# A change to a kernel

A Trainium2 kernel in Tile for eight cores. Each change is traced through the code before it is run; then its result is given, and at the end why.

## The inputs

From the reference program:

~~~python
kernel_name = 'mk_metaformer_d1_conv_nchw256_95ed28'
~~~

The reference program's inputs, by name, type and shape, before any split over the cores:

~~~text
x: bfloat16 [1, 256, 96, 96]
L0_conv_Wq: bfloat16 [256, 256]
L0_conv_bq: bfloat16 [256]
L0_conv_Wk: bfloat16 [256, 256]
L0_conv_bk: bfloat16 [256]
L0_conv_Wv: bfloat16 [256, 256]
L0_conv_bv: bfloat16 [256]
L0_ffn_attention_mask: bfloat16 [8, 1, 1, 4096]
L0_ffn_wr: bfloat16 [256, 1]
L0_ffn_br: bfloat16 [1]
L0_ffn_w1: bfloat16 [256, 1024]
L0_ffn_b1: bfloat16 [1024]
L0_ffn_w2: bfloat16 [1024, 256]
L0_ffn_b2: bfloat16 [256]
~~~

## The kernel

This version passes the check below.

~~~python
import contextlib
import numpy as np
import ml_dtypes
from concourse import mybir, bass
from concourse.libnrt import PhysicalAddress, get_fabric
from concourse.replica_groups import logical_to_physical_core_id
BF = mybir.dt.bfloat16
F32 = mybir.dt.float32
F16 = mybir.dt.float16
ALU = mybir.AluOpType
ACTF = mybir.ActivationFunctionType
AX = mybir.AxisListType
ET = mybir.EngineType
C, H, W = 256, 96, 96
NT = 1152
KSEL = 4607
NF = 23
def input_shard_spec():
    return {}
def _freqs():
    paired = [(0, 0), (0, 1), (1, 0), (1, 1), (1, -1)]
    single = [(-2, l) for l in (-2, -1, 0, 1)] + [(k, -2) for k in (-1, 0, 1)]
    return paired, single
def _bases():
    paired, single = _freqs()
    ana = np.zeros((8, 9, 128, NF), np.float64)
    syn = np.zeros((8, NF, 2, NT), np.float64)
    for r in range(8):
        rows = [4 * r + np.arange(4), 32 + 2 * r + np.arange(2), 48 + 2 * r + np.arange(2), 64 + 2 * r + np.arange(2), 80 + 2 * r + np.arange(2)]
        h = np.repeat(np.concatenate(rows), 96)
        w = np.tile(np.arange(96), 12)
        j = 0
        for (k, l) in paired + single:
            th = 2 * np.pi * ((k * h + l * w) % 96) / 96.0
            cs, sn = np.cos(th), np.sin(th)
            is_single = (k, l) in single
            m = 1.0 if (is_single or (k, l) == (0, 0)) else 2.0
            ana[r, :, :, j] = cs.reshape(9, 128)
            syn[r, j, 0] = m * cs
            if is_single:
                syn[r, j, 1] = sn
            j += 1
            if (k, l) == (0, 0):
                continue
            ana[r, :, :, j] = sn.reshape(9, 128)
            syn[r, j, 0] = m * sn
            if is_single:
                syn[r, j, 1] = -cs
            j += 1
        assert j == NF
    b = ml_dtypes.bfloat16
    return ana.transpose(0, 2, 1, 3).astype(b).copy(), syn.astype(b).copy()
def _search_tables():
    u = np.array([2.0 ** (max(p >> 2, 1) - 25) for p in range(125)])
    lowp = np.array([0.0] + list(np.cumsum(256 * u[:124])))
    tab = np.zeros((128, 10), np.float32)
    tab[:, 0], tab[:, 1] = 3e38, -3e38
    for p in range(124):
        below = u[max(p - 1, 0)]
        tab[p, 0] = lowp[p] - below / 2
        tab[p, 1] = -lowp[p + 1] - u[p + 1] / 2
        tab[p, 2] = 256 * below
        tab[p, 3] = u[p] - below
        if p < 123:
            tab[p, 4] = -256 * u[p + 1]
            tab[p, 5] = u[p + 1] - u[p]
    tab[0, 6], tab[0, 7] = -256 * u[0], u[0]
    for c in range(2):
        tab[:, 8 + c] = 2 * np.arange(128) + c - 0.25
    return tab
def _root_of(arm):
    base = arm.logical - arm.logical % 8
    z = PhysicalAddress.from_phys(logical_to_physical_core_id(base, arm.node_id_4), node_id=arm.node_id_4)
    mask = get_fabric().get_dma_mask(arm.pa.rid, int(arm.pa.se_id), z.rid, int(z.se_id))
    return z, mask
def kernel(tc, ins, outs):
    nc = tc.nc
    x, out = ins["x"], outs[0]
    pre, ffn = "L0_conv_", "L0_ffn_"
    v, a, g, pe = nc.vector, nc.scalar, nc.gpsimd, nc.tensor
    ana_np, syn_np = _bases()
    ana_d = nc.inline_tensor(ana_np, name="ana_basis")
    syn_d = nc.inline_tensor(syn_np, name="syn_basis")
    tab_d = nc.inline_tensor(_search_tables(), name="search")
    id_d = nc.inline_tensor(np.eye(128).astype(ml_dtypes.bfloat16), name="ident")
    with (
        tc.sbuf_pool(name="sb", bufs=1) as sb,
        tc.sbuf_pool(name="wk", bufs=3) as wk,
        tc.psum_pool(name="psC", bufs=1) as psC,
        tc.tile_pool(name="dr", bufs=1, space=bass.MemoryType.DRAM) as dr,
        tc.manual_schedule(engines={ET.PE, ET.Activation, ET.DVE, ET.Pool, ET.SP}),
    ):
        stack = contextlib.ExitStack()
        upper = contextlib.ExitStack()
        psA = stack.enter_context(tc.psum_pool(name="psA", bufs=2))
        psB = upper.enter_context(tc.psum_pool(name="psB", bufs=3))
        def pA(name="pa"):
            return psA.tile([128, 2, 512], F32, name=name, tag="A")
        def fill(ap, n):
            for _ in range(n):
                pe.matmul(ap, ones[:], ones[:, 0:1].to_broadcast([128, ap.shape[-1]]), start=True, stop=True)
        def pB(shape, dt=F32, name="pb"):
            return psB.tile(shape, dt, name=name, tag="B")
        def pC(shape, dt=F32, name="pc"):
            return psC.tile(shape, dt, name=name, tag="C")
        def recip_b(dst, src):
            with nc.allow_low_precision(reason="the factor multiplies bf16 data"):
                v.reciprocal(dst, src)
        ident = sb.tile([128, 128], BF, name="ident")
        a.dma_start(out=ident[:], in_=id_d[:])
        wv_n = sb.tile([128, 2, 256], BF, name="wv_n")
        wq_n = sb.tile([128, 2, 256], BF, name="wq_n")
        ones = sb.tile([128, 128], BF, name="ones")
        v.memset(ones[:], 1.0)
        mcol = sb.tile([128, 1], BF, name="mcol")
        v.memset(mcol[:], 1.0 / 256)
        bq_p = sb.tile([1, 261], BF, name="bq_p")
        bq3 = sb.tile([128, 768], BF, name="bq3")
        g.memset(bq3[:], 0.0)
        g.memset(bq3[32:33, :], 1.0)
        fc = sb.tile([128, 128], BF, name="fc")
        g.memset(fc[:], 0.0)
        cmo = sb.tile([128, 128], BF, name="cmo")
        v.memset(cmo[:], -1.0 / 256)
        warm = sb.tile([128, 1], F32, name="warm")
        a.activation(warm[:], ones[:, 0:1], ACTF.Sqrt)
        xc = sb.tile([128, 2, 3, 384], BF, name="xc")
        xv = x[0].rearrange("(q p) (t h) w -> p q t (h w)", p=128, t=3)
        ana = sb.tile([128, 9, NF], BF, name="ana")
        syn = [sb.tile([128, 2, 3, 384], BF, name=f"syn{q}") for q in range(2)]
        v.memset(syn[0][:], 0.0)
        g.memset(syn[1][:], 0.0)
        for arm in tc.SwitchCoreId([ET.SP], n=128):
            r = arm.logical % 8
            nc.sync.dma_start(out=xc[:, :, 0, :], in_=xv[:, :, 0, r * 384:(r + 1) * 384])
            for t in range(1, 3):
                for q in range(2):
                    nc.sync.dma_start(out=xc[:, q, t, :].rearrange("p (i w) -> p i w", i=2), in_=xv[:, q, t, :].rearrange("p (i o) -> p i o", i=2)[:, :, r * 192:(r + 1) * 192])
        nc.sync.dma_start(out=wv_n[:], in_=ins[pre + "Wv"].rearrange("(q p) c -> p q c", p=128))
        nc.sync.dma_start(out=wq_n[:], in_=ins[pre + "Wq"].rearrange("(q p) c -> p q c", p=128))
        for arm in tc.SwitchCoreId([ET.SP], n=128):
            r = arm.logical % 8
            nc.sync.dma_start(out=ana[:], in_=ana_d[r])
            for q in range(2):
                nc.sync.dma_start(out=syn[q][q * NF:(q + 1) * NF], in_=syn_d[r].rearrange("p j (t f) -> p j t f", t=3))
        nc.sync.dma_start(out=bq_p[0:1, 3:259], in_=ins[pre + "bq"].rearrange("(o n) -> o n", o=1))
        rows = sb.tile([14, 128], BF, name="rows")
        nc.sync.dma_start(out=rows[0:8, :], in_=ins[ffn + "b1"].rearrange("(m p) -> m p", p=128))
        nc.sync.dma_start(out=rows[8:10, :], in_=ins[ffn + "b2"].rearrange("(m p) -> m p", p=128))
        nc.sync.dma_start(out=rows[10:12, :], in_=ins[ffn + "wr"].rearrange("(m p) o -> m (p o)", p=128))
        nc.sync.dma_start(out=rows[12:14, :], in_=ins[pre + "bv"].rearrange("(m p) -> m p", p=128))
        w1 = sb.tile([128, 2, 1024], BF, name="w1")
        nc.sync.dma_start(out=w1[:], in_=ins[ffn + "w1"].rearrange("(q p) n -> p q n", p=128))
        br_b = sb.tile([128, 1], BF, name="br_b")
        nc.sync.dma_start(out=br_b[:], in_=ins[ffn + "br"].rearrange("(o n) -> o n", o=1).to_broadcast([128, 1]))
        tab = sb.tile([128, 10], F32, name="tab")
        nc.sync.dma_start(out=tab[:], in_=tab_d[:])
        w2 = sb.tile([128, 8, 256], BF, name="w2")
        nc.sync.dma_start(out=w2[:], in_=ins[ffn + "w2"].rearrange("(m p) n -> p m n", p=128))
        mmall = sb.tile([128, 8, 2, 4], F32, name="mmall")
        fall = sb.tile([128, 8, 2, NF], F16, name="fall")
        call = [sb.tile([128, 8, 4 if i == 0 else 2], F32, name=f"call{i}") for i in range(2)]
        big = [sb.tile([128, 7, 384], BF, name=f"big{n}") for n in range(2)]
        big += [sb.tile([128, 8, 192], BF, name=f"big{n}") for n in range(2, 10)]
        with tc.collective(
            replica_groups=[list(range(8))],
            shared_outs=[mmall[:], fall[:], *[c_[:] for c_ in call], *[b_[:] for b_ in big]],
            sems=20,
        ) as cc:
            sems = cc.sems
            cmd = sb.tile([128, 128], BF, name="cmd")
            v.tensor_scalar(cmd[:], ident[:], -1.0 / 256, None, ALU.add)
            identh = sb.tile([128, 128], F16, name="identh")
            v.tensor_copy(identh[:], ident[:])
            fill(psA.tile([128, 512], F32, name="pwm", tag="A")[:], 6)
            def transposes(src):
                pt = psA.tile([128, 2, 256], BF, name="pt", tag="A")
                for qc in range(2):
                    for qo in range(2):
                        pe.transpose(pt[:, qc, qo * 128:(qo + 1) * 128], src[:, qo, qc * 128:(qc + 1) * 128], ident[:])
                return pt
            def filler(n):
                fill(psA.tile([128, 512], F32, name="pwm", tag="A")[:], n)
            wqt = sb.tile([128, 2, 261], BF, name="wqt")
            wvt = sb.tile([128, 2, 256], BF, name="wvt")
            wvc = sb.tile([128, 2, 256], BF, name="wvc")
            def center(dst, srcs, halves=(0, 1)):
                for qo in halves:
                    for qi in range(2):
                        pe.matmul(dst(qo), (cmd if qo == qi else cmo)[:], srcs(qi), start=(qi == 0), stop=(qi == 1))
            mm = sb.tile([128, 2, 4], F32, name="mm")
            aab = sb.tile([128, 2, 3, 384], F16, name="aab")
            st1 = sb.tile([128, 9, 2], F32, name="st1")
            m2 = sb.tile([128, 9], F32, name="m2")
            rstd1 = sb.tile([128, 9], BF, name="rstd1")
            rb = sb.tile([128, 3, 384], BF, name="rb")
            xn = sb.tile([128, 2, 3, 384], BF, name="xn")
            xsq = [wk.tile([128, 2, 384], BF, name="xsq") for _ in range(3)]
            ax0 = sb.tile([128, 2, 384], BF, name="ax0")
            ax12 = [sb.tile([128, 2, 384], BF, name=f"ax12{q}") for q in range(2)]
            pst = pC([128, 9, 2], name="pst")
            prb = [None] * 3
            xms = {}
            def xm_half(t, q):
                xms[t, q] = pB([128, 384], name="xm") if (t, q) in ((0, 1), (2, 1)) else psA.tile([128, 384], F32, name="xm", tag="A")
                center(lambda _: xms[t, q][:], lambda qi: xc[:, qi, t, :], (q,))
            def xm_abs(t, q):
                a.activation((ax0[:, q] if t == 0 else ax12[q][:, t - 1, :]), xms[t, q][:], ACTF.Abs)
            def sums(t):
                for j in range(3):
                    for k, s_ in enumerate((xc[:, :, t, :], xsq[t][:])):
                        for qi in range(2):
                            pe.matmul(pst[:, 3 * t + j, k:k + 1], s_[:, qi, j * 128:(j + 1) * 128], mcol[:], start=(qi == 0), stop=(qi == 1))
            def var(sl, i):
                if i == 0:
                    v.tensor_copy(st1[:, sl, 0], pst[:, sl, 0])
                elif i == 1:
                    v.tensor_tensor(m2[:, sl], st1[:, sl, 0], st1[:, sl, 0], ALU.mult)
                else:
                    v.scalar_tensor_tensor(m2[:, sl], pst[:, sl, 1], 1e-6, m2[:, sl], ALU.add, ALU.subtract)
            def inv_sqrt(dst, src):
                v.reciprocal(src, src)
                a.activation(dst, src, ACTF.Sqrt)
            def bcast(col, dst, idx):
                for n, i in enumerate(idx):
                    pe.transpose(dst[:, n * 128:(n + 1) * 128], col[:, i:i + 1].to_broadcast([128, 128]), ident[:])
            def rstd_rows(t):
                prb[t] = pB([128, 384], BF, name="prb")
                bcast(rstd1, prb[t], [3 * t + j for j in range(3)])
            def extremes(src, n, q, k):
                s_ = wk.tile([128, 768], F16, name="scr")
                dst = s_[:, 0:384] if len(src.shape) == 2 else s_[:].rearrange("p (t f) -> p t f", t=2)
                if k == 0:
                    v.tensor_scalar(dst, src, 1.0 / 255, 0.0, ALU.mult, ALU.max, accum_out=mm[:, n, q:q + 1])
                else:
                    v.tensor_scalar(dst, src, -1.0, -60000.0, ALU.mult, ALU.max, accum_out=mm[:, n, 2 + q:3 + q])
            def scaled0(q):
                v.tensor_tensor(aab[:, q, 0, :], ax0[:, q, :], prb0[:], ALU.mult)
            def scaled12(q):
                v.tensor_tensor(aab[:, q, 1:3, :], ax12[q][:], prb12[:], ALU.mult)
            vc = sb.tile([128, 2, 3, 384], BF, name="vc")
            def value(t, halves=(0, 1)):
                for qo in halves:
                    late = (t, qo) == (2, 1)
                    pv = pB([128, 384], name="pv")
                    for qi in range(2):
                        pe.matmul(pv[:], wvc[:, qi, qo * 128:(qo + 1) * 128], xn[:, qi, t, :], start=(qi == 0), stop=(qi == 1))
                    if late:
                        v.tensor_scalar(vc[:, qo, t, :], pv[:], cols[:, 12 + qo:13 + qo], None, ALU.add)
                    else:
                        a.activation(vc[:, qo, t, :], pv[:], ACTF.Identity, bias=cols[:, 12 + qo:13 + qo])
            w1c = sb.tile([128, 2, 1024], BF, name="w1c")
            s0_, s12 = slice(0, 3), slice(3, 9)
            v.tensor_tensor(xsq[0][:], xc[:, :, 0, :], xc[:, :, 0, :], ALU.mult)
            v.tensor_tensor(xsq[1][:], xc[:, :, 1, :], xc[:, :, 1, :], ALU.mult)
            xm_half(0, 0)
            xm_abs(0, 0)
            sums(0)
            xm_half(0, 1)
            for i in range(3):
                var(s0_, i)
            inv_sqrt(rstd1[:, s0_], m2[:, s0_])
            xm_abs(0, 1)
            v.tensor_tensor(xsq[2][:], xc[:, :, 2, :], xc[:, :, 2, :], ALU.mult)
            sums(1)
            xm_half(1, 0)
            xm_abs(1, 0)
            rstd_rows(0)
            prb0 = prb[0]
            sums(2)
            rstd_rows(0)
            a.copy(rb[:, 0, :], prb[0][:])
            xm_half(1, 1)
            xm_abs(1, 1)
            g.tensor_tensor(xn[:, :, 0, :], xc[:, :, 0, :], rb[:, 0:1, :].to_broadcast([128, 2, 384]), ALU.mult)
            scaled0(0)
            var(s12, 0)
            scaled0(1)
            var(s12, 1)
            extremes(aab[:, 0, 0, :], 0, 0, 0)
            var(s12, 2)
            inv_sqrt(rstd1[:, s12], m2[:, s12])
            for q in range(2):
                xm_half(2, q)
                xm_abs(2, q)
            extremes(aab[:, 0, 0, :], 0, 0, 1)
            extremes(aab[:, 1, 0, :], 0, 1, 0)
            extremes(aab[:, 1, 0, :], 0, 1, 1)
            def rows12():
                p_ = pB([128, 2, 384], BF, name="prb12")
                for t in range(2):
                    bcast(rstd1, p_[:, t, :], [3 * (t + 1) + j for j in range(3)])
                return p_
            prb12 = rows12()
            pt_v = transposes(wv_n)
            a.copy(wvt[:], pt_v[:])
            pw = psA.tile([128, 14], BF, name="pw", tag="A")
            pe.transpose(pw[:], rows[:], ident[0:14, 0:14])
            cols = sb.tile([128, 14], F32, name="cols")
            a.copy(cols[:], pw[:])
            prb12b = rows12()
            a.copy(rb[:, 1:3, :], prb12b[:])
            scaled12(0)
            pair = []
            for op in (ALU.max, ALU.min):
                pair.append(wk.tile([128, 384], F16, name="pair"))
                i16 = mybir.dt.int16
                g.tensor_tensor(pair[-1][:].bitcast(i16), aab[:, 0, 1, :].bitcast(i16), aab[:, 0, 2, :].bitcast(i16), op)
            scaled12(1)
            extremes(aab[:, 1, 1:3, :], 1, 1, 0)
            extremes(aab[:, 1, 1:3, :], 1, 1, 1)
            extremes(pair[0][:], 1, 0, 0)
            extremes(pair[1][:], 1, 0, 1)
            pv_ = psA.tile([128, 2, 256], F32, name="pvc", tag="A")
            center(lambda q: pv_[:, q, :], lambda q: wvt[:, q, :])
            a.copy(wvc[:], pv_[:])
            pt_q = transposes(wq_n)
            a.copy(wqt[:, :, 3:259], pt_q[:])
            pw1s = []
            def w1_center(k, qs):
                p1 = pA("pw1")
                pw1s.append(p1)
                center(lambda q: p1[:, q, :], lambda q: w1[:, q, k * 512:(k + 1) * 512], qs)
            for q in range(2):
                value(0, (q,))
                w1_center(0, (q,))
                if q == 0:
                    a.copy(w1c[:, 0, 0:512], pw1s[0][:, 0, :])
            w1_center(1, (0, 1))
            floor_b = sb.tile([128, 1], F32, name="floor_b")
            g.memset(floor_b[:], -1025.0)
            i0 = cc.remote_dma_broadcast_einops(mmall[:].rearrange("p r t k -> p r (t k)"), mm[:].rearrange("p t k -> p (t k)"), remote_sem=sems[0], repeat="R p f -> S p R f")
            cc.wait_inc(sems[0], i0, acquire=[mmall[:]])
            def normalised(t, e):
                e.tensor_tensor(xn[:, :, t, :], xc[:, :, t, :], rb[:, t:t + 1, :].to_broadcast([128, 2, 384]), ALU.mult)
            normalised(1, g)
            g.tensor_copy(bq_p[0:1, 0:3], bq_p[0:1, 256:259])
            g.tensor_copy(bq_p[0:1, 259:261], bq_p[0:1, 3:5])
            normalised(2, g)
            for t, o0 in enumerate((3, 0, 5)):
                g.tensor_copy(bq3[0:1, t * 256:(t + 1) * 256], bq_p[0:1, o0:o0 + 256])
            g.tensor_copy(wqt[:, :, 0:3], wqt[:, :, 256:259])
            g.tensor_copy(wqt[:, :, 259:261], wqt[:, :, 3:5])
            wrb = sb.tile([128, 2], BF, name="wrb")
            g.tensor_copy(wrb[:], cols[:, 10:12])
            mx = sb.tile([128, 4], F32, name="mx")
            v.tensor_reduce(mx[:], mmall[:].rearrange("p r t k -> p k (r t)"), axis=AX.X, op=ALU.max)
            sc = sb.tile([128, 2], F32, name="sc")
            bi = sb.tile([128, 2], F32, name="bi")
            den = sb.tile([128, 2], F32, name="den")
            v.scalar_tensor_tensor(den[:], mx[:, 2:4], 1.0 / 255, mx[:, 0:2], ALU.mult, ALU.add)
            v.reciprocal(sc[:], den[:])
            for q in range(2):
                v.tensor_scalar(bi[:, q:q + 1], mx[:, 2 + q:3 + q], sc[:, q:q + 1], 1024.5 + 1.0 / 4096, ALU.mult, ALU.add)
            qh = sb.tile([128, 2, 3, 384], F16, name="qh")
            qt = sb.tile([128, 6, 256], BF, name="qt")
            qt2 = [sb.tile([128, 3, 128], BF, name=f"qt2{q}") for q in range(2)]
            pq = [None] * 3
            def quant(t):
                for q in range(2):
                    if t == 2:
                        a.activation(qh[:, q, t, :], aab[:, q, t, :], ACTF.Identity, scale=sc[:, q:q + 1], bias=bi[:, q:q + 1])
                    else:
                        v.tensor_scalar(qh[:, q, t, :], aab[:, q, t, :], sc[:, q:q + 1], bi[:, q:q + 1], ALU.mult, ALU.add)
                if t == 2:
                    pq[t] = [pf_([128, 3, 128], F16, name="pq") for pf_ in (pB, pC)]
                else:
                    p_ = pB([128, 3, 256], F16, name="pq")
                    pq[t] = [p_[:, :, 0:128], p_[:, :, 128:256], p_]
                for q in range(2):
                    for j in range(3):
                        pe.transpose(pq[t][q][:, j, :], qh[:, q, t, j * 128:(j + 1) * 128], identh[:])
            def unbias(t):
                if t == 2:
                    a.activation(qt2[0][:], pq[t][0][:], ACTF.Identity, bias=floor_b[:])
                    v.tensor_scalar(qt2[1][:], pq[t][1][:], -1025.0, None, ALU.add)
                else:
                    v.tensor_scalar(qt[:, 3 * t:3 * t + 3, :], pq[t][2][:], -1025.0, None, ALU.add)
            def dft(t):
                for i in range(3 * t, 3 * t + 3):
                    for q in range(2):
                        pe.matmul(pf[:, q, 0:NF], (qt2[q][:, i - 6, :] if t == 2 else qt[:, i, q * 128:(q + 1) * 128]), ana[:, i, :], start=(i == 0), stop=(i == 8))
            for t in range(3):
                quant(t)
            a.copy(w1c[:, 1, 0:512], pw1s[1][:, 1, :])
            pf = pA("pf")
            for t in range(3):
                unbias(t)
                dft(t)
            a.copy(w1c[:, :, 512:1024], pw1s[2][:])
            fl = sb.tile([128, 2, NF], F16, name="fl")
            v.tensor_scalar(fl[:], pf[:, :, 0:NF], 1.0 / 16, None, ALU.mult)
            i1 = cc.remote_dma_broadcast_einops(fall[:].rearrange("p r q f -> p r (q f)"), fl[:].rearrange("p q f -> p (q f)"), remote_sem=sems[1], repeat="R p f -> S p R f")
            cc.wait_inc(sems[1], i1, acquire=[fall[:]])
            value(1)
            value(2, (0,))
            pfa = pA("pfa")
            pfc = pfa[0:2 * NF, 0, 0:128]
            for r in range(8):
                pe.matmul(pfc, fall[:, r, :, :].rearrange("p q f -> p (q f)"), identh[:], start=(r == 0), stop=(r == 7))
            v.tensor_scalar(fc[0:2 * NF], pfc, 16.0 / (H * W), None, ALU.mult)
            value(2, (1,))
            fq = sb.tile([128, 2, 3, 384], BF, name="fq")
            x1 = sb.tile([128, 2, 3, 384], BF, name="x1")
            xs = sb.tile([128, 2, 3, 384], BF, name="xs")
            mk = sb.tile([128, 3, 8], BF, name="mk")
            mkx = sb.tile([128, 3, 17, 8], BF, name="mkx")
            v2 = sb.tile([128, 9], F32, name="v2")
            rm = sb.tile([128, 18], BF, name="rm")
            rstd2, mr2 = rm[:, 0:9], rm[:, 9:18]
            w16 = sb.tile([128, 9], F16, name="w16")
            sq, s2 = {}, {}
            def js(j):
                return slice(j * 128, (j + 1) * 128)
            upper.close()
            psQ = upper.enter_context(tc.psum_pool(name="psQ", bufs=1))
            psB = upper.enter_context(tc.psum_pool(name="psM", bufs=1))
            pris = {}
            def parts(j, q):
                if (j, q) == (2, 0):
                    pri = [pB([128, 384], name="pri0")[:], pC([128, 384], name="pri1")[:]]
                else:
                    p_ = pA("pri")
                    pri = [p_[:, k, 0:384] for k in range(2)]
                    pris[j, q] = p_
                for k in range(2):
                    pe.matmul(pri[k].rearrange("p (t f) -> p t f", t=3), fc[:], syn[q][:, k, :, js(j)], start=True, stop=True)
                if (j, q) == (2, 0):
                    pris[j, q] = pri
            def squares(j, q):
                sq[j, q] = wk.tile([128, 2, 384], BF, name="sq", bufs=4)
                if (j, q) == (1, 0):
                    ri = wk.tile([128, 2, 384], BF, name="ri", bufs=1)
                    v.tensor_copy(ri[:], pris[j, q][:, :, 0:384])
                    v.tensor_tensor(sq[j, q][:], ri[:], ri[:], ALU.mult)
                elif (j, q) == (2, 0):
                    for k in range(2):
                        a.activation(sq[j, q][:, k, :], pris[j, q][k], ACTF.Square)
                else:
                    a.activation(sq[j, q][:], pris[j, q][:, :, 0:384], ACTF.Square)
            def magnitude(j, q):
                pm = wk.tile([128, 384], BF, name="sqs", bufs=3)
                v.tensor_tensor(pm[:], sq[j, q][:, 0, :], sq[j, q][:, 1, :], ALU.add)
                a.activation(fq[:, q, :, js(j)], pm[:].rearrange("p (t f) -> p t f", t=3), ACTF.Sqrt)
            pQs = {}
            def query_tile(j):
                pQs[j] = (psA if j == 1 else psQ).tile([128, 2, 512], F32, name="pQ", tag="A" if j == 1 else "Q")[:].rearrange("p a b -> p (a b)")
            def query_bias(j):
                if j not in pQs:
                    query_tile(j)
                pe.matmul(pQs[j][:, 0:512], ones[:], bq3[:, 0:512], start=True, stop=False)
                pe.matmul(pQs[j][:, 512:768], ones[:], bq3[:, 512:768], start=True, stop=False)
            def project(j, q):
                for t in (0, 2, 1):
                    o0 = (3, 0, 5)[t]
                    pe.matmul(pQs[j][:, t * 256:(t + 1) * 256], fq[:, q, t, js(j)], wqt[:, q, o0:o0 + 256], start=False, stop=(q == 1 and t != 0))
            def top(j):
                v.tensor_reduce(mk[:, j, :], pQs[j][:, 0:768].rearrange("p (a b) -> p b a", b=8), axis=AX.X, op=ALU.max)
            def spread(j):
                dst, src = mkx[:, j], mk[:, j:j + 1, :].to_broadcast([128, 17, 8])
                if j == 1:
                    a.copy(dst, src)
                else:
                    v.tensor_copy(dst, src)
            vms = {}
            pms = {}
            def mask_t(j):
                pms[j] = (pB if j == 2 else pC)([128, 384], BF, name="pm")
                for t in range(3):
                    s0 = (0, 3, 6)[t]
                    pe.transpose(pms[j][:, js(t)], mkx[:, j].rearrange("p a b -> p (a b)")[:, s0:s0 + 128], ident[:])
            def first_a(j):
                vms[j] = wk.tile([128, 2, 3, 128], BF, name="vm")
                v.tensor_tensor(vms[j][:], vc[:, :, :, js(j)], pms[j][:].rearrange("p (o t f) -> p o t f", o=1, t=3).to_broadcast([128, 2, 3, 128]), ALU.mult)
            def add_x(e, j, qs):
                e.tensor_tensor(x1[:, qs, :, js(j)], vms[j][:, qs], xc[:, qs, :, js(j)], ALU.add)
            def square(e, j, qs):
                src = x1[:, qs, :, js(j)]
                if j not in s2:
                    s2[j] = wk.tile([128, 2, 3, 128], BF, name="s2")
                if e is a:
                    a.activation(s2[j][:, qs], src, ACTF.Square)
                else:
                    e.tensor_tensor(s2[j][:, qs], src, src, ALU.mult)
            both, q0, q1 = slice(0, 2), slice(0, 1), slice(1, 2)
            def filler2(n):
                if "Q" not in pQs:
                    pQs["Q"] = pA("pwm")
                fill(pQs["Q"][:, 0, :], n)
            def sums_k(j, k):
                for t in range(3):
                    for q in range(2):
                        src = s2[j][:, q, t, :] if k == 1 else x1[:, q, t, js(j)]
                        col = wrc[:, q:q + 1] if k == 2 else mcol[:]
                        dst = psk[k][:, 3 * t + j:3 * t + j + 1]
                        pe.matmul(dst, src, col, start=(q == 0), stop=(q == 1))
            parts(0, 0)
            parts(0, 1)
            query_bias(0)
            squares(0, 0)
            squares(0, 1)
            magnitude(0, 0)
            pbd = pC([128, 2], name="pbd")
            center(lambda q: pbd[:, q:q + 1], lambda q: wrb[:, q:q + 1])
            wrc = sb.tile([128, 2], BF, name="wrc")
            a.copy(wrc[:], pbd[:])
            brf = sb.tile([128, 1], F32, name="brf")
            g.tensor_copy(brf[:], br_b[:])
            first = sb.tile([128, 2], F32, name="first")
            g.tensor_scalar(first[:], tab[:, 0:2], brf[:], None, ALU.subtract)
            start_b = sb.tile([128, 2], BF, name="start_b")
            g.tensor_copy(start_b[:], tab[:, 6:8])
            st = {}
            magnitude(0, 1)
            parts(1, 0)
            parts(1, 1)
            squares(1, 0)
            squares(1, 1)
            parts(2, 0)
            project(0, 0)
            project(0, 1)
            squares(2, 0)
            magnitude(1, 0)
            parts(2, 1)
            query_bias(1)
            top(0)
            squares(2, 1)
            magnitude(1, 1)
            spread(0)
            magnitude(2, 0)
            project(1, 0)
            query_bias(2)
            magnitude(2, 1)
            mask_t(0)
            first_a(0)
            add_x(g, 0, both)
            project(1, 1)
            top(1)
            spread(1)
            project(2, 0)
            project(2, 1)
            top(2)
            spread(2)
            psf = pA("pst2")
            pst2 = psf[:, 0, 0:9]
            fill(psf[:, 1, :], 3)
            mask_t(1)
            square(a, 0, both)
            first_a(1)
            mask_t(2)
            first_a(2)
            add_x(g, 1, q0)
            add_x(v, 1, q1)
            add_x(v, 2, both)
            square(a, 1, q1)
            square(a, 1, q0)
            square(v, 2, both)
            psq = psQ.tile([128, 9], F32, name="psq", tag="Q")
            psr = pC([128, 9], name="psr")
            psk = (pst2, psq, psr)
            warm2 = sb.tile([128, 1], F32, name="warm2")
            st2 = sb.tile([128, 9], F32, name="st2")
            fill(psf[:, 1, :], 2)
            sums_k(0, 0)
            sums_k(0, 1)
            sums_k(0, 2)
            filler2(1)
            sums_k(1, 0)
            sums_k(1, 2)
            sums_k(2, 0)
            filler2(1)
            sums_k(1, 1)
            a.activation(v2[:], pst2, ACTF.Square)
            a.copy(st2[:], pst2)
            sums_k(2, 1)
            v.scalar_tensor_tensor(v2[:], psq[:], 1e-5, v2[:], ALU.add, ALU.subtract)
            sums_k(2, 2)
            filler2(2)
            inv_sqrt(rstd2, v2[:])
            a.activation(warm2[:], v2[:, 0:1], ACTF.Gelu_apprx_tanh)
            v.tensor_tensor(w16[:], psr[:], rstd2, ALU.mult)
            v.tensor_tensor(mr2, st2[:], rstd2, ALU.mult)
            wb = sb.tile([128, 3, 384], F16, name="wb")
            wsb = sb.tile([128, 3, 384], F32, name="wsb")
            rc = sb.tile([128, 2, 3, 384], BF, name="rc")
            x1s = sb.tile([128, 2, 3, 384], BF, name="x1s")
            upper.close()
            stack.close()
            psB = stack.enter_context(tc.psum_pool(name="psF", bufs=3))
            psY = stack.enter_context(tc.psum_pool(name="psY", bufs=4))
            bk = [psY.tile([128, 2, 384], F16 if n < 2 else BF, name=f"bk{n}", tag="Y") for n in range(3)]
            late = sb.tile([128, 4, 384], BF, name="late")
            def second(t, p_):
                if t == 0:
                    for q in range(2):
                        v.tensor_tensor(xs[:, q, t, :], x1[:, q, t, :], p_, ALU.mult)
                else:
                    v.tensor_tensor(xs[:, :, t, :], x1[:, :, t, :], p_.rearrange("p (o f) -> p o f", o=1).to_broadcast([128, 2, 384]), ALU.mult)
            def cols3(t):
                return [3 * t + j for j in range(3)]
            cnt = [sb.tile([128, 2, 2 - i], F32, name=f"cnt{i}") for i in range(2)]
            def wrow():
                for t in range(3):
                    dst = wps(t)
                    for j in range(3):
                        pe.transpose(dst[:, js(j)], w16[:, 3 * t + j:3 * t + j + 1].to_broadcast([128, 128]), identh[:])
            def wps(t):
                return bk[0][:, t, :] if t < 2 else bk[1][:, 0, :]
            def wcount(k):
                src = bk[0][:].rearrange("p t f -> p (t f)") if k == 0 else wps(2)
                for c in range(2):
                    scr2 = wk.tile([128, 1152], F16, name="scr2")
                    v.tensor_scalar(scr2[:, 0:768 - 384 * k], src, first[:, c:c + 1], 0.0, ALU.is_ge, ALU.add, accum_out=cnt[0][:, c, k:k + 1])
            def wcopy(k):
                if k == 0:
                    v.tensor_scalar(wb[:, 0:2, :], bk[0][:], brf[:], None, ALU.add)
                else:
                    v.tensor_scalar(wb[:, 2, :], wps(2), brf[:], None, ALU.add)
            def count(i):
                if i == 1:
                    for c in range(2):
                        scr2 = wk.tile([128, 1152], F16, name="scr2")
                        v.tensor_scalar(scr2[:], wb[:].rearrange("p t f -> p (t f)"), st["cand"][:, c:c + 1], 0.0, ALU.is_ge, ALU.add, accum_out=cnt[1][:, c, :])
                ii = cc.remote_dma_broadcast_einops(call[i][:], cnt[i][:].rearrange("p c k -> p (c k)"), remote_sem=sems[2 + i], repeat="R p f -> S p R f")
                cc.wait_inc(sems[2 + i], ii, acquire=[call[i][:]])
            def narrow_0():
                pn = pC([128, 2], name="pn")
                pe.matmul(pn[:], ones[:], start_b[:], start=True, stop=False)
                tot = sb.tile([128, 2], F32, name="tot0")
                v.tensor_reduce(tot[:], call[0][:].rearrange("p r (c k) -> p c r k", c=2), axis=AX.XY, op=ALU.add)
                moves = sb.tile([128, 2, 2], BF, name="moves")
                for c, op in enumerate((ALU.is_ge, ALU.is_lt)):
                    v.scalar_tensor_tensor(moves[:, c, :], tot[:, c:c + 1].to_broadcast([128, 2]), float(KSEL), tab[:, 2 + 2 * c:4 + 2 * c], op, ALU.mult)
                for c in range(2):
                    pe.matmul(pn[:], ones[:], moves[:, c, :], start=False, stop=(c == 1))
                st["lu"] = sb.tile([128, 2], F32, name="lu")
                v.tensor_copy(st["lu"][:], pn[:])
                st["cand"] = sb.tile([128, 2], F32, name="cand")
                v.tensor_scalar(st["cand"][:], tab[:, 8:10], st["lu"][:, 1:2], st["lu"][:, 0:1], ALU.mult, ALU.add)
            def base_1():
                st["base"] = sb.tile([128, 1], F32, name="base")
                v.scalar_tensor_tensor(st["base"][:], st["lu"][:, 1:2], -1.25, st["lu"][:, 0:1], ALU.mult, ALU.add)
            def narrow_1():
                tot = sb.tile([128, 2], F32, name="tot1")
                v.tensor_reduce(tot[:], call[1][:].rearrange("p r c -> p c r"), axis=AX.X, op=ALU.add)
                ind = sb.tile([128, 2], BF, name="ind1")
                v.tensor_scalar(ind[:], tot[:], float(KSEL), None, ALU.is_ge)
                pn = pC([128, 1], name="pn1")
                for c in range(2):
                    pe.matmul(pn[:], ones[:], ind[:, c:c + 1], start=(c == 0), stop=(c == 1))
                st["thr"] = sb.tile([128, 1], F32, name="thr")
                v.tensor_scalar(st["thr"][:], pn[:], st["lu"][:, 1:2], st["base"][:], ALU.mult, ALU.add)
            def resid_a(t):
                (v if t == 2 else g).tensor_tensor(x1s[:, :, t, :], x1[:, :, t, :], xs[:, :, t, :], ALU.add)
            def resid_b(t):
                (g if t == 0 else v).tensor_tensor(rc[:, :, t, :], x1s[:, :, t, :], late[:, 1 + t:2 + t, :].to_broadcast([128, 2, 384]), ALU.subtract)
            ov = out[0].rearrange("(q p) h w -> p q (h w)", p=128)
            ywl = {}
            ybl = {}
            def biased(t, q):
                ybl[t, q] = wk.tile([128, 384], BF, name="yb")
                a.activation(ybl[t, q][:], yl[t, q][:], ACTF.Identity, bias=cols[:, 8 + q:9 + q])
            def before(t, q):
                ywl[t, q] = wk.tile([128, 384], BF, name="ywp")
                v.tensor_tensor(ywl[t, q][:], ybl[t, q][:], wb[:, t, :], ALU.mult)
            pieces = []
            def finish(t, q):
                yw = wk.tile([128, 384], BF, name="yw")
                if (t, q) in ywl:
                    v.scalar_tensor_tensor(yw[:], wb[:, t, :], st["thr"][:], ywl[t, q][:], ALU.is_ge, ALU.mult)
                else:
                    v.scalar_tensor_tensor(yw[:], yl[t, q][:], cols[:, 8 + q:9 + q], wsb[:, t, :], ALU.add, ALU.mult)
                res = sb.tile([128, 384], BF, name=f"res{t}{q}")
                v.tensor_tensor(res[:], yw[:], rc[:, q, t, :], ALU.add)
                n = 2 * t + q
                slots = [(32 * i, 32 * i + 32, 4 + 4 * n + i, 0) for i in range(4)]
                o0 = t * 3072
                stores = [(ov[:, q, o0:o0 + 384], res[:])]
                for p0, p1, *_ in slots:
                    stores.append((ov[p0:p1, q, o0 + 384:o0 + 3072], big[n][p0:p1].rearrange("p r f -> p (r f)")))
                pieces.append((n, res, slots, stores))
            def halves(i):
                return slice(i * 192, (i + 1) * 192)
            def finish2(t, i, q):
                n = 4 * t - 2 + 2 * i + q
                yw = wk.tile([128, 192], BF, name="yw2")
                v.scalar_tensor_tensor(yw[:], yl[t, i, q][:], cols[:, 8 + q:9 + q], wsb[:, t, halves(i)], ALU.add, ALU.mult)
                v.tensor_tensor(big[n][:, 0, :], yw[:], rc[:, q, t, halves(i)], ALU.add)
                o0 = 3072 * t + i * 1536
                stores = [(ov[:, q, o0:o0 + 1536], big[n][:].rearrange("p r f -> p (r f)"))]
                pieces.append((n, big[n][:, 0, :], [(0, 128, 10 + n, 1)], stores))
            def select(t):
                v.scalar_tensor_tensor(wsb[:, t, :], wb[:, t, :], st["thr"][:], wb[:, t, :], ALU.is_ge, ALU.mult)
            prb2 = pB([128, 384], BF, name="prb2")
            bcast(rstd2, prb2, cols3(0))
            second(0, prb2[:])
            wrow()
            rowb = sb.tile([12, 128], BF, name="rowb")
            rowd = dr.tile([12, 128], BF, name="rowd")
            wcount(0)
            wcount(1)
            count(0)
            wcopy(0)
            wcopy(1)
            resid_a(0)
            def rows_late():
                prow = pC([12, 128], BF, name="prow")
                pe.transpose(prow[:], rm[:, 6:18], ident[:])
                a.copy(rowb[:], prow[:])
                nc.sync.dma_start(out=rowd[:], in_=rowb[:])
                nc.sync.dma_start(out=late[:].rearrange("p k f -> p (k f)"), in_=rowd[:].flatten().rearrange("(o n) -> o n", o=1).to_broadcast([128, 1536]))
            def rows_1():
                bcast(rstd2, bk[2][:, 0, :], cols3(1))
            hooks = {
                (0, 0): rows_late,
                (0, 2): rows_1,
                (0, 4.75): lambda: (narrow_0(), count(1), second(1, bk[2][:, 0, :]), base_1(), resid_b(0), resid_a(1)),
                (1, 6): lambda: second(2, late[:, 0, :]),
                (2, 2): lambda: resid_a(2),
                (2, 3): lambda: select(2),
                (2, 7): lambda: resid_b(2),
            }
            hsl, yl = {}, {}
            def up(t, m):
                if m == 0:
                    hsl[t] = sb.tile([128, 8, 384], BF, name="hs", tag="hs", bufs=2)
                ph = pB([128, 384], name="ph")
                for q in range(2):
                    pe.matmul(ph[:], w1c[:, q, m * 128:(m + 1) * 128], xs[:, q, t, :], start=(q == 0), stop=(q == 1))
                a.activation(hsl[t][:, m, :], ph[:], ACTF.Gelu_apprx_tanh, bias=cols[:, m:m + 1])
            def down(t, m, q):
                if m == 0:
                    yl[t, q] = psY.tile([128, 384], F32, name="y", tag="Y")
                pe.matmul(yl[t, q][:], w2[:, m, q * 128:(q + 1) * 128], hsl[t][:, m, :], start=(m == 0), stop=(m == 7))
            def at(t, m):
                if (t, m) in hooks:
                    hooks[t, m]()
            parts4 = [(1, 0), (1, 1), (2, 0), (2, 1)]
            def up2(k, m):
                t, i = parts4[k]
                if k and m != 0:
                    at(k, m)
                if (i, m) == (0, 0):
                    hsl[t] = sb.tile([128, 8, 384], BF, name="hs2", bufs=2)
                ph = pB([128, 192], name="ph2")
                for q in range(2):
                    pe.matmul(ph[:], w1c[:, q, m * 128:(m + 1) * 128], xs[:, q, t, halves(i)], start=(q == 0), stop=(q == 1))
                a.activation(hsl[t][:, m, halves(i)], ph[:], ACTF.Gelu_apprx_tanh, bias=cols[:, m:m + 1])
            def down2(k, m, q):
                t, i = parts4[k]
                if m == 0:
                    yl[t, i, q] = psY.tile([128, 192], F32, name="y2", tag="Y")
                pe.matmul(yl[t, i, q][:], w2[:, m, q * 128:(q + 1) * 128], hsl[t][:, m, halves(i)], start=(m == 0), stop=(m == 7))
                if m == 7:
                    finish2(t, i, q)
            ahead = [(k, m) for k in range(4) for m in range(8)]
            for m in range(8):
                at(0, m)
                up(0, m)
                at(0, m + 0.5)
                if m >= 2:
                    down(0, m - 2, 0)
                at(0, m + 0.75)
                if m >= 6:
                    down(0, m - 6, 1)
            for m, q, w in ((2, 1, 0), (3, 1, 0), (6, 0, 1), (7, 0, 1), (4, 1, 1), (5, 1, 0), (6, 1, 1), (7, 1, 1)):
                down(0, m, q)
                if (m, q) == (7, 0):
                    biased(0, 0)
                if (m, q) == (5, 1):
                    narrow_1()
                if (m, q) == (7, 1):
                    biased(0, 1)
                    before(0, 0)
                    finish(0, 0)
                    before(0, 1)
                    finish(0, 1)
                    select(1)
                    resid_b(1)
                if w:
                    up2(*ahead.pop(0))
            LAG = 32 - len(ahead)
            for n in range(32):
                k, m = divmod(n + LAG, 8)
                kd, md = divmod(n, 8)
                if kd and md < 4:
                    for e in range(2):
                        down2(kd - 1, 2 * md + e, 1)
                if k < 4:
                    up2(*ahead.pop(0))
                down2(kd, md, 0)
            for m in range(8):
                down2(3, m, 1)
            for arm in tc.SwitchCoreId([ET.Pool], n=128):
                z, mask = _root_of(arm)
                r = arm.logical % 8
                for n, src, slots, _ in pieces:
                    for p0, p1, k, s1 in slots:
                        if r == 0:
                            cc.wait_inc(sems[k], 80, acquire=[big[n][p0:p1, s1:, :]])
                        else:
                            cc.remote_dma(big[n][p0:p1, r - 1 + s1, :], src[p0:p1], remote_sem=sems[k], pid=z.pnc, routing_id=z.rid, dma_engine_mask=mask)
            for arm in tc.SwitchCoreId([ET.SP], n=128):
                if arm.logical % 8 == 0:
                    todo = [s_ for *_, stores in pieces for s_ in stores]
                    todo.insert(1, todo.pop(5))
                    for o_, i_ in todo:
                        nc.sync.dma_start(out=o_, in_=i_)
            stack.close()
~~~

## The check

Each version is built for the chip and then run in the instruction-level simulator with its race detector on. The run must end, and the outputs must be finite and agree with the reference within bounds. A version can fail by a data race, a semaphore race, a deadlock, NaN or inf, wrong values, a read of memory that it has not written, or a refusal by the build. The simulator fills memory that was never written with NaN and refuses most reads of bytes that still belong to an earlier tile. Tile gives a tile its slot at its first write; tiles of one tag take their slots in the order in which the code first writes them, while other ready work may be reordered; a deadlock over slots is found when the kernel is built. The race detector takes semaphore waits and drains, with what follows from them, as order. Queue order serves between TensorE's matmuls and transposes, except in the row-tile case below; on another engine it does not order a compute instruction's write after an earlier compute instruction's read, whatever the distance. It also counts as data races, when nothing orders them, two engines on one PSUM bank and 32-partition quadrant, reads included; two matmuls from different row tiles of one tiling mode into one bank and quadrant; and two Pool instructions in which different Q7 cores both read or both write the same 16 partitions, the cores being counted from each operand's start partition. A wait on an engine's compute instruction covers its earlier compute instructions. Most reads of SBUF or PSUM bytes last written under another tensor's name are refused, padding included.

## Change 1, to the kernel above

~~~diff
--- before.py
+++ after.py
@@ -26,7 +26,7 @@
     ana = np.zeros((8, 9, 128, NF), np.float64)
     syn = np.zeros((8, NF, 2, NT), np.float64)
     for r in range(8):
-        rows = [4 * r + np.arange(4), 32 + 2 * r + np.arange(2), 48 + 2 * r + np.arange(2), 64 + 2 * r + np.arange(2), 80 + 2 * r + np.arange(2)]
+        rows = [4 * r + np.arange(4), 32 + 4 * r + np.arange(4), 64 + 2 * r + np.arange(2), 80 + 2 * r + np.arange(2)]
         h = np.repeat(np.concatenate(rows), 96)
         w = np.tile(np.arange(96), 12)
         j = 0
@@ -132,10 +132,11 @@
         g.memset(syn[1][:], 0.0)
         for arm in tc.SwitchCoreId([ET.SP], n=128):
             r = arm.logical % 8
-            nc.sync.dma_start(out=xc[:, :, 0, :], in_=xv[:, :, 0, r * 384:(r + 1) * 384])
-            for t in range(1, 3):
-                for q in range(2):
-                    nc.sync.dma_start(out=xc[:, q, t, :].rearrange("p (i w) -> p i w", i=2), in_=xv[:, q, t, :].rearrange("p (i o) -> p i o", i=2)[:, :, r * 192:(r + 1) * 192])
+            for t in range(2):
+                nc.sync.dma_start(out=xc[:, :, t, :], in_=xv[:, :, t, r * 384:(r + 1) * 384])
+            for i in range(2):
+                o0 = i * 1536 + r * 192
+                nc.sync.dma_start(out=xc[:, :, 2, i * 192:(i + 1) * 192], in_=xv[:, :, 2, o0:o0 + 192])
         nc.sync.dma_start(out=wv_n[:], in_=ins[pre + "Wv"].rearrange("(q p) c -> p q c", p=128))
         nc.sync.dma_start(out=wq_n[:], in_=ins[pre + "Wq"].rearrange("(q p) c -> p q c", p=128))
         for arm in tc.SwitchCoreId([ET.SP], n=128):
@@ -160,12 +161,12 @@
         mmall = sb.tile([128, 8, 2, 4], F32, name="mmall")
         fall = sb.tile([128, 8, 2, NF], F16, name="fall")
         call = [sb.tile([128, 8, 4 if i == 0 else 2], F32, name=f"call{i}") for i in range(2)]
-        big = [sb.tile([128, 7, 384], BF, name=f"big{n}") for n in range(2)]
-        big += [sb.tile([128, 8, 192], BF, name=f"big{n}") for n in range(2, 10)]
+        big = [sb.tile([128, 7, 384], BF, name=f"big{n}") for n in range(4)]
+        big += [sb.tile([128, 8, 192], BF, name=f"big{n}") for n in range(4, 8)]
         with tc.collective(
             replica_groups=[list(range(8))],
             shared_outs=[mmall[:], fall[:], *[c_[:] for c_ in call], *[b_[:] for b_ in big]],
-            sems=20,
+            sems=22,
         ) as cc:
             sems = cc.sems
             cmd = sb.tile([128, 128], BF, name="cmd")
@@ -673,7 +674,8 @@
                 res = sb.tile([128, 384], BF, name=f"res{t}{q}")
                 v.tensor_tensor(res[:], yw[:], rc[:, q, t, :], ALU.add)
                 n = 2 * t + q
-                slots = [(32 * i, 32 * i + 32, 4 + 4 * n + i, 0) for i in range(4)]
+                w = 32 if n < 3 else 64
+                slots = [(p, p + w, 4 + 4 * n + p // w, 0) for p in range(0, 128, w)]
                 o0 = t * 3072
                 stores = [(ov[:, q, o0:o0 + 384], res[:])]
                 for p0, p1, *_ in slots:
@@ -681,14 +683,14 @@
                 pieces.append((n, res, slots, stores))
             def halves(i):
                 return slice(i * 192, (i + 1) * 192)
-            def finish2(t, i, q):
-                n = 4 * t - 2 + 2 * i + q
+            def finish2(i, q):
+                n = 4 + 2 * i + q
                 yw = wk.tile([128, 192], BF, name="yw2")
-                v.scalar_tensor_tensor(yw[:], yl[t, i, q][:], cols[:, 8 + q:9 + q], wsb[:, t, halves(i)], ALU.add, ALU.mult)
-                v.tensor_tensor(big[n][:, 0, :], yw[:], rc[:, q, t, halves(i)], ALU.add)
-                o0 = 3072 * t + i * 1536
+                v.scalar_tensor_tensor(yw[:], yl[2, i, q][:], cols[:, 8 + q:9 + q], wsb[:, 2, halves(i)], ALU.add, ALU.mult)
+                v.tensor_tensor(big[n][:, 0, :], yw[:], rc[:, q, 2, halves(i)], ALU.add)
+                o0 = 6144 + i * 1536
                 stores = [(ov[:, q, o0:o0 + 1536], big[n][:].rearrange("p r f -> p (r f)"))]
-                pieces.append((n, big[n][:, 0, :], [(0, 128, 10 + n, 1)], stores))
+                pieces.append((n, big[n][:, 0, :], [(0, 128, 14 + n, 1)], stores))
             def select(t):
                 v.scalar_tensor_tensor(wsb[:, t, :], wb[:, t, :], st["thr"][:], wb[:, t, :], ALU.is_ge, ALU.mult)
             prb2 = pB([128, 384], BF, name="prb2")
@@ -714,11 +716,11 @@
             hooks = {
                 (0, 0): rows_late,
                 (0, 2): rows_1,
-                (0, 4.75): lambda: (narrow_0(), count(1), second(1, bk[2][:, 0, :]), base_1(), resid_b(0), resid_a(1)),
-                (1, 6): lambda: second(2, late[:, 0, :]),
-                (2, 2): lambda: resid_a(2),
-                (2, 3): lambda: select(2),
-                (2, 7): lambda: resid_b(2),
+                (0, 4.75): lambda: (down(0, 0, 1), narrow_0(), count(1), second(1, bk[2][:, 0, :]), base_1(), resid_b(0), resid_a(1)),
+                (1, 2): lambda: (before(0, 1), finish(0, 1), second(2, late[:, 0, :]), select(1)),
+                (1, 8): lambda: resid_b(1),
+                (2, 3): lambda: (finish(1, 0), finish(1, 1)),
+                (2, 4): lambda: (resid_a(2), select(2), resid_b(2)),
             }
             hsl, yl = {}, {}
             def up(t, m):
@@ -735,62 +737,56 @@
             def at(t, m):
                 if (t, m) in hooks:
                     hooks[t, m]()
-            parts4 = [(1, 0), (1, 1), (2, 0), (2, 1)]
-            def up2(k, m):
-                t, i = parts4[k]
-                if k and m != 0:
-                    at(k, m)
-                if (i, m) == (0, 0):
-                    hsl[t] = sb.tile([128, 8, 384], BF, name="hs2", bufs=2)
+            hs2 = sb.tile([128, 8, 384], BF, name="hs2")
+            LAG = 3
+            steps = [(i, m) for i in range(2) for m in range(8)]
+            def up2(n):
+                i, m = steps[n]
+                if i == 0:
+                    at(2, m)
                 ph = pB([128, 192], name="ph2")
                 for q in range(2):
-                    pe.matmul(ph[:], w1c[:, q, m * 128:(m + 1) * 128], xs[:, q, t, halves(i)], start=(q == 0), stop=(q == 1))
-                a.activation(hsl[t][:, m, halves(i)], ph[:], ACTF.Gelu_apprx_tanh, bias=cols[:, m:m + 1])
-            def down2(k, m, q):
-                t, i = parts4[k]
+                    pe.matmul(ph[:], w1c[:, q, m * 128:(m + 1) * 128], xs[:, q, 2, halves(i)], start=(q == 0), stop=(q == 1))
+                a.activation(hs2[:, m, halves(i)], ph[:], ACTF.Gelu_apprx_tanh, bias=cols[:, m:m + 1])
+            for t in range(2):
+                for m in range(8):
+                    at(t, m)
+                    up(t, m)
+                    at(t, m + 0.5)
+                    if m >= 2:
+                        down(t, m - 2, 0)
+                    at(t, m + 0.75)
+                    if (t, m) in ((0, 6), (0, 7)):
+                        down(t, m - 5, 1)
+                at(t, 8)
+                for n, (m, q) in enumerate(((0, 1), (1, 1), (6, 0), (2, 1), (7, 0), (3, 1), (4, 1), (5, 1), (6, 1), (7, 1)) if t else ((3, 1), (6, 0), (4, 1), (7, 0), (5, 1), (6, 1), (7, 1))):
+                    down(t, m, q)
+                    if not t and n == 3:
+                        biased(0, 0)
+                    if not t and n == 6:
+                        narrow_1()
+                        biased(0, 1)
+                        before(0, 0)
+                        finish(0, 0)
+                    if t and n in (4, 6, 8):
+                        up2((4, 6, 8).index(n))
+            def down2(i, m, q):
                 if m == 0:
-                    yl[t, i, q] = psY.tile([128, 192], F32, name="y2", tag="Y")
-                pe.matmul(yl[t, i, q][:], w2[:, m, q * 128:(q + 1) * 128], hsl[t][:, m, halves(i)], start=(m == 0), stop=(m == 7))
+                    yl[2, i, q] = psY.tile([128, 192], F32, name="y2", tag="Y")
+                pe.matmul(yl[2, i, q][:], w2[:, m, q * 128:(q + 1) * 128], hs2[:, m, halves(i)], start=(m == 0), stop=(m == 7))
                 if m == 7:
-                    finish2(t, i, q)
-            ahead = [(k, m) for k in range(4) for m in range(8)]
-            for m in range(8):
-                at(0, m)
-                up(0, m)
-                at(0, m + 0.5)
-                if m >= 2:
-                    down(0, m - 2, 0)
-                at(0, m + 0.75)
-                if m >= 6:
-                    down(0, m - 6, 1)
-            for m, q, w in ((2, 1, 0), (3, 1, 0), (6, 0, 1), (7, 0, 1), (4, 1, 1), (5, 1, 0), (6, 1, 1), (7, 1, 1)):
-                down(0, m, q)
-                if (m, q) == (7, 0):
-                    biased(0, 0)
-                if (m, q) == (5, 1):
-                    narrow_1()
-                if (m, q) == (7, 1):
-                    biased(0, 1)
-                    before(0, 0)
-                    finish(0, 0)
-                    before(0, 1)
-                    finish(0, 1)
-                    select(1)
-                    resid_b(1)
-                if w:
-                    up2(*ahead.pop(0))
-            LAG = 32 - len(ahead)
-            for n in range(32):
-                k, m = divmod(n + LAG, 8)
-                kd, md = divmod(n, 8)
-                if kd and md < 4:
-                    for e in range(2):
-                        down2(kd - 1, 2 * md + e, 1)
-                if k < 4:
-                    up2(*ahead.pop(0))
-                down2(kd, md, 0)
-            for m in range(8):
-                down2(3, m, 1)
+                    finish2(i, q)
+            for n in range(3, 11):
+                up2(n)
+                down2(0, n - LAG, 0)
+            for n in range(11, 15):
+                for m in range(2):
+                    down2(0, 2 * (n - 11) + m, 1)
+                up2(n)
+            up2(15)
+            for q in range(2):
+                for m in range(8):
+                    down2(1, m, q)
             for arm in tc.SwitchCoreId([ET.Pool], n=128):
                 z, mask = _root_of(arm)
                 r = arm.logical % 8
~~~

### Trace

1. The diff in order, no judgement.
   - `_bases`: `rows` becomes 4 rows at 4r, 4 at 32+4r, 2 at 64+2r, 2 at 80+2r.
   - Loads of `xc`: t=0,1 as one 384-wide run each for both q; t=2 as two 192-wide halves.
   - `big`: four tiles [128,7,384], then four [128,8,192]; `sems` goes from 20 to 22.
   - `finish`: slot width `w` is 32 for n<3, else 64. `finish2(i, q)` serves only t=2, n=4+2i+q, semaphore 14+n.
   - `hooks`: `down(0,0,1)` moves into (0,4.75); finish, second, select and resid calls move.
   - Loops: t=1 runs through `up`/`down`; t=2 runs through `up2`/`down2` over `hs2`. PSUM tags B, C and Y are touched.

2. Do the basis, the load and the stores agree on pixels? For r=1, t=1 the load reads `xv[:, :, 1, 384:768]`, which is rows 36..39; the basis has 32+4=36..39. For t=2, `o0` = 192 and 1728, so rows 66,67 and 82,83; the basis has 64+2 and 80+2. That is 12 rows times 96 = 1152 = 9*128. Both sides of each DMA have shape [128,2,384] or [128,2,192], and `xc` is covered fully (0:192 and 192:384 for t=2). For output, t=1 stores `res` at 3072:3456 for core 0 and `big[2]` or `big[3]` at 3456:6144, 7*384=2688 wide; slot r-1=0 lands at 3456, row 36. For t=2, `o0 = 6144 + i * 1536`, 8*192=1536 wide, row 0 being core 0's own. They agree.

3. Do two slots share a semaphore? n=0: 4..7. n=1: 8..11. n=2: 12..15. n=3, w=64: `4 + 4 * n + p // w` gives 16 and 17. n=4..7: 18..21. The last index is 21 of 22, and 0..3 stay with the broadcasts. No collision.

4. Does 80 hold for 64 partitions? The passing code waits for 80 after seven senders both with 32-partition slots and with whole 128-partition slots. So that total does not move with partition count there, and the senders' `mask` is unchanged. So 64 likely behaves as the two widths around it. Each sender still issues one `remote_dma` per slot. Closed.

5. Are the remote bytes clean on the root? For n<4 `s1` is 0, rows r-1 = 0..6 of a 7-row tile; the root never writes those tiles itself. For n>=4, `s1` is 1, rows 1..7, while the root's `finish2` writes row 0 only. Each store of `big` reads partitions covered by the `acquire` of the same p0:p1: n=3 has 0:64 and 64:128, n=2 has four. `todo.pop(5)`: piece 0 has five stores, so index 5 is still piece 1's `res` store. All eight tiles are listed in `shared_outs`.

6. Space. `big` was 2*5376+8*3072=35328 bytes and is 4*5376+4*3072=33792. `res10` and `res11` add 1536. `hs2` falls from two buffers to one, 6144 bytes less. SBUF use shrinks; PSUM pools stay at 1+3+4 banks.

7. Tag Y, four slots, in order of first write. `bk0` and `bk1` come in `wrow`; `bk2` in `rows_1` at (0,2), ahead of `down(0,0,0)` later in m=2. y(0,0) takes slot 3. y(0,1) is first written in hook (0,4.75) and takes `bk0`'s slot; its readers are `wcount(0)` and `wcopy(0)`, coded before the loop, so DVE does not need PE's later work to release it. y(1,0), at t=1 m=2, takes `bk1`: `wcount(1)` and `wcopy(1)` are done. y(1,1), in t=1's tail, takes `bk2`: its reader `second(1, ...)` is in (0,4.75).

8. The four y2 tiles. y2(0,0) at n=3 needs y(0,0), whose only reader is `biased(0,0)`, since `finish(0,0)` finds (0,0) in `ywl`. y2(0,1) at n=11 needs y(0,1), read by `biased(0,1)`. y2(1,0) and y2(1,1), after `up2(15)`, need y(1,0) and y(1,1), read by `finish(1, q)` at hook (2,3), i.e. in `up2(3)`. Every release is coded before its taker and depends on nothing later. No cycle.

9. Are the accumulations complete and ordered? t=0: q=0 gets m=0..5 in the loop, then 6, 7. q=1 gets 0 in the hook, `m - 5` = 1 and 2 at m=6,7, then 3,4,5,6,7. Tail index 3 is (7,0), so `biased(0,0)` follows its stop; index 6 is (7,1), so `biased(0,1)` does too. t=1: q=0 0..5, 6, 7; q=1 0..7 in order. t=2: `down2(0, n - 3, 0)` runs 0..7 for n=3..10; n=11..14 give q=1 pairs 0,1 to 6,7; i=1 is a full loop. `up2`: 0,1,2 in the tail, 3..10, 11..14, 15, each once. Each `down2` reads an m that `up2` produced: at n=3, m=0; at n=10, m=7.

10. Is every value ready before its first read? `thr`: `narrow_1` runs in t=0's tail, ahead of `finish(0,0)` and of `select(1)` in (1,2). `ybl[0,1]` precedes `before(0,1)`. `xs` t=1 is made in (0,4.75), before `up(1,0)`; t=2 in (1,2), before `up2(0)`. `rc` t=1: `resid_a(1)` in (0,4.75), `resid_b(1)` at `at(t, 8)`, before `finish(1,0)`. `wsb` and `rc` t=2 are made in (2,4), `up2(4)`; the first `finish2` is at n=10. Hooks (2,3) and (2,4) fire since i is 0 there. `late` is DMA'd from hook (0,0).

11. Could a stall become a cycle? PE at `narrow_1` waits for DVE's `ind1`, which waits for broadcast 1, sent in (0,4.75). DVE and ACT reach there through earlier work only: `biased(0,0)` needs PE's (7,0), already issued. The C tag runs prow, pn, pn1, each read before the next. Tag B has three slots freed by Gelu reads in PE order.

12. The new fourth `yw` tile reuses the first's slot with only DVE touching it. Its previous reader is `finish(0,0)`'s add. Tile tracks that WAR as it does for the `yw2` tiles on three slots, and other engines' waits lie between. Operands of moved DVE calls keep their shapes; one PSUM input each; no Pool instruction gains a PSUM operand.

13. Weighing: no fault was reached. The riskiest new access is y2(1,0) and y2(1,1) over the t=1 accumulators, closed by `(2, 3): lambda: (finish(1, 0), finish(1, 1))`; next is the 64-partition slot against 80, supported by both neighbouring widths. The forecast is a pass.

Verdict before the run: it passes the check (chance of passing: 85 in 100).

### Result

The version passed the check.

## Why change 1 passed

A near version read memory that it had not written, or went out of bounds:

~~~text
concourse.bass_interp.WorkerFailure: Worker process crashed during simulation: 1 (exit code 1), 2 (exit code 1), 3 (exit code 1), 4 (exit code 1), 5 (exit code 1), 6 (exit code 1), 7 (exit code 1), 8 (exit code 1)
Worker 1 raised RuntimeError: Attempt to read data for sbuf tensor xs_1373 (id: 81) accessed memory that's uninitialized
(The other workers' errors are in this exception's `raised`, and on stderr.)
~~~

From that version to this one (the hunks that bear on the fault; 4 others are left out):

~~~diff
--- before.py
+++ after.py
@@ -717,5 +717,9 @@
                 (0, 0): rows_late,
                 (0, 2): rows_1,
-                (0, 4.75): lambda: (narrow_0(), count(1), second(2, late[:, 0, :]), base_1(), resid_b(0), resid_a(2), resid_a(1), resid_b(1)),
+                (0, 4.75): lambda: (down(0, 0, 1), narrow_0(), count(1), second(1, bk[2][:, 0, :]), base_1(), resid_b(0), resid_a(1)),
+                (1, 2): lambda: (before(0, 1), finish(0, 1), second(2, late[:, 0, :]), select(1)),
+                (1, 8): lambda: resid_b(1),
+                (2, 3): lambda: (finish(1, 0), finish(1, 1)),
+                (2, 4): lambda: (resid_a(2), select(2), resid_b(2)),
             }
             hsl, yl = {}, {}
@@ -737,66 +741,51 @@
             LAG = 3
             steps = [(i, m) for i in range(2) for m in range(8)]
-            def up2(k, m):
+            def up2(n):
+                i, m = steps[n]
+                if i == 0:
+                    at(2, m)
                 ph = pB([128, 192], name="ph2")
                 for q in range(2):
-                    pe.matmul(ph[:], w1c[:, q, m * 128:(m + 1) * 128], xs[:, q, 2, halves(k)], start=(q == 0), stop=(q == 1))
-                a.activation(hs2[:, m, halves(k)], ph[:], ACTF.Gelu_apprx_tanh, bias=cols[:, m:m + 1])
-            def down2(k, m, q):
+                    pe.matmul(ph[:], w1c[:, q, m * 128:(m + 1) * 128], xs[:, q, 2, halves(i)], start=(q == 0), stop=(q == 1))
+                a.activation(hs2[:, m, halves(i)], ph[:], ACTF.Gelu_apprx_tanh, bias=cols[:, m:m + 1])
+            for t in range(2):
+                for m in range(8):
+                    at(t, m)
+                    up(t, m)
+                    at(t, m + 0.5)
+                    if m >= 2:
+                        down(t, m - 2, 0)
+                    at(t, m + 0.75)
+                    if (t, m) in ((0, 6), (0, 7)):
+                        down(t, m - 5, 1)
+                at(t, 8)
+                for n, (m, q) in enumerate(((0, 1), (1, 1), (6, 0), (2, 1), (7, 0), (3, 1), (4, 1), (5, 1), (6, 1), (7, 1)) if t else ((3, 1), (6, 0), (4, 1), (7, 0), (5, 1), (6, 1), (7, 1))):
+                    down(t, m, q)
+                    if not t and n == 3:
+                        biased(0, 0)
+                    if not t and n == 6:
+                        narrow_1()
+                        biased(0, 1)
+                        before(0, 0)
+                        finish(0, 0)
+                    if t and n in (4, 6, 8):
+                        up2((4, 6, 8).index(n))
+            def down2(i, m, q):
                 if m == 0:
-                    yl[2, k, q] = psY.tile([128, 192], F32, name="y2", tag="Y")
-                pe.matmul(yl[2, k, q][:], w2[:, m, q * 128:(q + 1) * 128], hs2[:, m, halves(k)], start=(m == 0), stop=(m == 7))
+                    yl[2, i, q] = psY.tile([128, 192], F32, name="y2", tag="Y")
+                pe.matmul(yl[2, i, q][:], w2[:, m, q * 128:(q + 1) * 128], hs2[:, m, halves(i)], start=(m == 0), stop=(m == 7))
                 if m == 7:
-                    finish2(k, q)
-                    if (k, q) == (0, 0):
-                        second(1, bk[2][:, 0, :])
-                    if (k, q) == (0, 1):
-                        select(1)
-            ahead = [(up2, k, m) for k in range(2) for m in range(8)] + [(up, 1, m) for m in range(8)]
-            def up_next():
-                f, k, m = ahead.pop(0)
-                f(k, m)
-            for m in range(8):
-                at(0, m)
-                up(0, m)
-                at(0, m + 0.5)
-                if m >= 2:
-                    down(0, m - 2, 0)
-                at(0, m + 0.75)
-                if m >= 6:
-                    down(0, m - 6, 1)
-            for m, q, w in ((2, 1, 0), (3, 1, 0), (6, 0, 1), (7, 0, 1), (4, 1, 1), (5, 1, 0), (6, 1, 0), (7, 1, 0)):
-                down(0, m, q)
-                if (m, q) == (7, 0):
-                    biased(0, 0)
-                if (m, q) == (5, 1):
-                    narrow_1()
-                if (m, q) == (7, 1):
-                    biased(0, 1)
-                    before(0, 0)
-                    finish(0, 0)
-                    before(0, 1)
-                    finish(0, 1)
-                    select(2)
-                    resid_b(2)
-                if w:
-                    up_next()
-            for n in range(16):
-                kd, md = divmod(n, 8)
-                if kd and md < 4:
-                    for e in range(2):
-                        down2(0, 2 * md + e, 1)
-                up_next()
-                down2(kd, md, 0)
-            for n in range(4):
-                for e in range(2):
-                    down2(1, 2 * n + e, 1)
-                up_next()
-                down(1, n, 0)
-            up_next()
-            for m, q in ((4, 0), (5, 0), (0, 1), (6, 0), (1, 1), (2, 1), (7, 0), (3, 1), (4, 1), (5, 1), (6, 1), (7, 1)):
-                down(1, m, q)
-                if (m, q) == (7, 0):
-                    finish(1, 0)
-            finish(1, 1)
+                    finish2(i, q)
+            for n in range(3, 11):
+                up2(n)
+                down2(0, n - LAG, 0)
+            for n in range(11, 15):
+                for m in range(2):
+                    down2(0, 2 * (n - 11) + m, 1)
+                up2(n)
+            up2(15)
+            for q in range(2):
+                for m in range(8):
+                    down2(1, m, q)
             for arm in tc.SwitchCoreId([ET.Pool], n=128):
                 z, mask = _root_of(arm)
~~~

The change moves producers and readers of `xs` between hooks, so it could most easily have broken by a residual add reading a slice of `xs` that nothing had yet written. The rule comes from the check and the message: most reads of SBUF that was never written are refused, as this read of `xs` was.

In the passing version the hook `(0, 4.75)` lists `second(1, bk[2][:, 0, :])` before `resid_a(1)`. `second(1, ...)` writes `xs[:, :, 1, :]` and `resid_a(1)` reads it on Pool. For t=2, `second(2, late[:, 0, :])` stands in `(1, 2)` and `resid_a(2)` in `(2, 4)`; t=0 is written by `second(0, prb2[:])` before `resid_a(0)`.

The near version's hook called `resid_a(1)`, but its only `second(1, bk[2][:, 0, :])` stood in `down2`, under `(k, q) == (0, 0)` at m=7. That call comes after the t=0 loop, while the hook fires inside it at m=4. So t=1 of `xs` had no writer when `resid_a(1)` read it, on every worker. The message names `xs_1373` as uninitialized but not the reading instruction; `resid_a(1)` is the first read of t=1 in the printed order. t=2 was written there by `second(2, late[:, 0, :])` earlier in the same hook.

The trace in hindsight. The forecast was right. Two sentences are too broad. Step 11 says that tag B is freed by Gelu reads; its first tile, `prb2`, is freed by DVE's reads in `second(0, prb2[:])`. Step 12's "one PSUM input each" should be at most one, since `select`, `second(2, late[:, 0, :])` and the residual adds read no PSUM. Step 10 decided it, though it compared `second(1, ...)` only with `up(1,0)`; the earlier reader is `resid_a(1)` in the same hook, where the order in the tuple is what matters. Step 4 rested on a total of 80 whose make-up is not printed, and step 12 asserted the wait between the first `yw` tile's read and the fourth's write without naming it. The pass settles both for the simulator only; nothing here was run on a chip. The other counts hold on recounting: semaphores 4 to 21, 33792 bytes per partition for `big`, eight banks, and the tag Y order.

To carry over. When calls are moved between hooks of an unrolled schedule, list for each slice of a shared tile its one writer and its first reader, and compare their order inside one hook's tuple too.
